# Rescheduling the per-group mixing pipeline in the first pass: the type-mean product, the V projection and the skip projection move to earlier pieces on the PE and vector engines

A Trainium2 kernel in raw Bass, reviewed for correctness before it was run.

## The reference

~~~python
import numpy as np
import jax
import jax.numpy as jnp
def _softmax(x, axis=-1):
    return jax.nn.softmax(x, axis=axis)
def _gelu(x):
    return jax.nn.gelu(x, approximate=True)
def _silu(x):
    return jax.nn.silu(x)
def _sigmoid(x):
    return jax.nn.sigmoid(x)
def _layernorm(x, axis=-1, eps=1e-05):
    m = jnp.mean(x, axis=axis, keepdims=True)
    v = jnp.var(x, axis=axis, keepdims=True)
    return (x - m) / jnp.sqrt(v + eps)
def _scatter_add(tgt, idx, src, axis=0):
    return tgt.at[idx].add(src)
def _segment_sum(src, seg, n):
    return jax.ops.segment_sum(src, seg, n)
kernel_name = 'mk_gps_d1_gnn_r8_f2d083'
def setup_inputs(seed: int=0):
    np.random.seed(seed)
    _w = jnp.asarray
    def _rec_inputs():
        import jax
        import jax.numpy as jnp
        _gk = jax.random.key(seed)
        x = -0.0003713 + 1 * jax.random.normal(jax.random.fold_in(_gk, 1), (6250, 256), jnp.float32)
        src = jax.random.randint(jax.random.fold_in(_gk, 2), (100000,), 0, 6250, jnp.int32)
        dst = jnp.minimum((6250 * jax.random.uniform(jax.random.fold_in(_gk, 3), (100000,)) ** 2.0).astype(jnp.int32), 49999)
        _o = jnp.argsort(dst, stable=True)
        src = src[_o]
        dst = dst[_o]
        edge_type_4 = jax.random.randint(jax.random.fold_in(_gk, 12), (100000,), 0, 4, jnp.int32)
        return (x, src, dst, edge_type_4)
    x, src, dst, edge_type_4 = _rec_inputs()
    def _L0_gnn_setup():
        import jax, jax.numpy as jnp
        import numpy as np
        N = 6250
        E = 100000
        IN = 256
        H = 4
        C = 64
        NUM_EDGE_TYPES = 4
        key = jax.random.key(seed)
        ks = jax.random.split(key, 12)
        s = 1.0 / np.sqrt(IN)
        return {'x': jax.random.normal(ks[0], (N, IN), jnp.float32), 'edge_index': jax.random.randint(ks[1], (2, E), 0, N, jnp.int64), 'edge_type_ids': jax.random.randint(ks[2], (E,), 0, NUM_EDGE_TYPES, jnp.int64), 'edge_emb': jax.random.normal(ks[3], (NUM_EDGE_TYPES, IN), jnp.float32), 'Wq': jax.random.uniform(ks[4], (IN, H * C), jnp.float32, -s, s), 'bq': jnp.zeros((H * C,), jnp.float32), 'Wk': jax.random.uniform(ks[5], (IN, H * C), jnp.float32, -s, s), 'bk': jnp.zeros((H * C,), jnp.float32), 'Wv': jax.random.uniform(ks[6], (IN, H * C), jnp.float32, -s, s), 'bv': jnp.zeros((H * C,), jnp.float32), 'Ws': jax.random.uniform(ks[7], (IN, H * C), jnp.float32, -s, s), 'bs': jnp.zeros((H * C,), jnp.float32)}
    _L0_gnn_all = _L0_gnn_setup()
    _L0_gnn_in = {k: v for k, v in _L0_gnn_all.items() if k in ('edge_emb', 'Wq', 'bq', 'Wk', 'bk', 'Wv', 'bv', 'Ws', 'bs')}
    del _L0_gnn_all
    def _L0_mix_setup():
        import jax, jax.numpy as jnp
        import numpy as np
        DIM = 256
        HEADS = 4
        HEAD_DIM = DIM // HEADS
        MLP_HIDDEN = DIM * 3
        B, N = (8, 512)
        EPS = 1e-05
        def _layernorm(x, g, b):
            mu = jnp.mean(x, axis=-1, keepdims=True)
            var = jnp.mean(jnp.square(x - mu), axis=-1, keepdims=True)
            return (x - mu) * jax.lax.rsqrt(var + EPS) * g + b
        key = jax.random.key(seed)
        ks = jax.random.split(key, 8)
        s = 0.02
        return {'x': jax.random.normal(ks[0], (B, N, DIM), dtype=jnp.float32), 'w_qkv': jax.random.normal(ks[1], (DIM, 3 * DIM), dtype=jnp.float32) * s, 'b_qkv': jnp.zeros((3 * DIM,), dtype=jnp.float32), 'norm_g': jnp.ones((DIM,), dtype=jnp.float32), 'norm_b': jnp.zeros((DIM,), dtype=jnp.float32), 'w_fc1': jax.random.normal(ks[2], (DIM, MLP_HIDDEN), dtype=jnp.float32) * s, 'b_fc1': jnp.zeros((MLP_HIDDEN,), dtype=jnp.float32), 'w_fc2': jax.random.normal(ks[3], (MLP_HIDDEN, DIM), dtype=jnp.float32) * s, 'b_fc2': jnp.zeros((DIM,), dtype=jnp.float32)}
    _L0_mix_all = _L0_mix_setup()
    _L0_mix_in = {k: v for k, v in _L0_mix_all.items() if k in ('w_qkv', 'b_qkv', 'norm_g', 'norm_b', 'w_fc1', 'b_fc1', 'w_fc2', 'b_fc2')}
    del _L0_mix_all
    def _L0_ffn_setup():
        import jax, jax.numpy as jnp
        import numpy as np
        BN_EPS = 0.001
        def _bn(h, g, b, m, v):
            return g * (h - m) * jax.lax.rsqrt(v + BN_EPS) + b
        key = jax.random.key(seed)
        ks = jax.random.split(key, 8)
        B, F, Df = (256, 64, 256)
        E, H, D = (8, 256, 256)
        s1 = 1.0 / np.sqrt(Df)
        s2 = 1.0 / np.sqrt(H)
        return {'x': jax.random.normal(ks[0], (B, F, Df), jnp.float32), 'Wr': jax.random.normal(ks[1], (Df, E), jnp.float32) * s1, 'br': jnp.zeros((E,), jnp.float32), 'W1': jax.random.normal(ks[2], (E, Df, H), jnp.float32) * s1, 'b1': jnp.zeros((E, H), jnp.float32), 'g1': jnp.ones((E, H), jnp.float32), 'be1': jnp.zeros((E, H), jnp.float32), 'm1': jnp.zeros((E, H), jnp.float32), 'v1': jnp.ones((E, H), jnp.float32), 'W2': jax.random.normal(ks[3], (E, H, H), jnp.float32) * s2, 'b2': jnp.zeros((E, H), jnp.float32), 'g2': jnp.ones((E, H), jnp.float32), 'be2': jnp.zeros((E, H), jnp.float32), 'm2': jnp.zeros((E, H), jnp.float32), 'v2': jnp.ones((E, H), jnp.float32), 'Wo': jax.random.normal(ks[4], (E, H, D), jnp.float32) * s2, 'bo': jnp.zeros((E, D), jnp.float32)}
    _L0_ffn_all = _L0_ffn_setup()
    _L0_ffn_in = {k: v for k, v in _L0_ffn_all.items() if k in ('Wr', 'br', 'W1', 'b1', 'g1', 'be1', 'm1', 'v1', 'W2', 'b2', 'g2', 'be2', 'm2', 'v2', 'Wo', 'bo')}
    del _L0_ffn_all
    return {'x': x, 'src': src, 'dst': dst, 'edge_type_4': edge_type_4, 'L0_gnn_edge_emb': _L0_gnn_in['edge_emb'], 'L0_gnn_Wq': _L0_gnn_in['Wq'], 'L0_gnn_bq': _L0_gnn_in['bq'], 'L0_gnn_Wk': _L0_gnn_in['Wk'], 'L0_gnn_bk': _L0_gnn_in['bk'], 'L0_gnn_Wv': _L0_gnn_in['Wv'], 'L0_gnn_bv': _L0_gnn_in['bv'], 'L0_gnn_Ws': _L0_gnn_in['Ws'], 'L0_gnn_bs': _L0_gnn_in['bs'], 'L0_mix_w_qkv': _L0_mix_in['w_qkv'], 'L0_mix_b_qkv': _L0_mix_in['b_qkv'], 'L0_mix_norm_g': _L0_mix_in['norm_g'], 'L0_mix_norm_b': _L0_mix_in['norm_b'], 'L0_mix_w_fc1': _L0_mix_in['w_fc1'], 'L0_mix_b_fc1': _L0_mix_in['b_fc1'], 'L0_mix_w_fc2': _L0_mix_in['w_fc2'], 'L0_mix_b_fc2': _L0_mix_in['b_fc2'], 'L0_ffn_Wr': _L0_ffn_in['Wr'], 'L0_ffn_br': _L0_ffn_in['br'], 'L0_ffn_W1': _L0_ffn_in['W1'], 'L0_ffn_b1': _L0_ffn_in['b1'], 'L0_ffn_g1': _L0_ffn_in['g1'], 'L0_ffn_be1': _L0_ffn_in['be1'], 'L0_ffn_m1': _L0_ffn_in['m1'], 'L0_ffn_v1': _L0_ffn_in['v1'], 'L0_ffn_W2': _L0_ffn_in['W2'], 'L0_ffn_b2': _L0_ffn_in['b2'], 'L0_ffn_g2': _L0_ffn_in['g2'], 'L0_ffn_be2': _L0_ffn_in['be2'], 'L0_ffn_m2': _L0_ffn_in['m2'], 'L0_ffn_v2': _L0_ffn_in['v2'], 'L0_ffn_Wo': _L0_ffn_in['Wo'], 'L0_ffn_bo': _L0_ffn_in['bo']}
def reference(x, src, dst, edge_type_4, L0_gnn_edge_emb, L0_gnn_Wq, L0_gnn_bq, L0_gnn_Wk, L0_gnn_bk, L0_gnn_Wv, L0_gnn_bv, L0_gnn_Ws, L0_gnn_bs, L0_mix_w_qkv, L0_mix_b_qkv, L0_mix_norm_g, L0_mix_norm_b, L0_mix_w_fc1, L0_mix_b_fc1, L0_mix_w_fc2, L0_mix_b_fc2, L0_ffn_Wr, L0_ffn_br, L0_ffn_W1, L0_ffn_b1, L0_ffn_g1, L0_ffn_be1, L0_ffn_m1, L0_ffn_v1, L0_ffn_W2, L0_ffn_b2, L0_ffn_g2, L0_ffn_be2, L0_ffn_m2, L0_ffn_v2, L0_ffn_Wo, L0_ffn_bo):
    import jax
    import jax.numpy as jnp
    def _L0_gnn_ref(x, edge_index, edge_type_ids, edge_emb, Wq, bq, Wk, bk, Wv, bv, Ws, bs):
        import jax, jax.numpy as jnp
        import numpy as np
        N = 6250
        E = 100000
        IN = 256
        H = 4
        C = 64
        NUM_EDGE_TYPES = 4
        src, dst = (edge_index[0], edge_index[1])
        ef = edge_emb[edge_type_ids]
        esum = jax.ops.segment_sum(ef, src, num_segments=N)
        cnt = jax.ops.segment_sum(jnp.ones((ef.shape[0], 1), ef.dtype), src, num_segments=N)
        x = x + esum / jnp.maximum(cnt, 1.0)
        q = (x @ Wq + bq).reshape(N, H, C)
        k = (x @ Wk + bk).reshape(N, H, C)
        v = (x @ Wv + bv).reshape(N, H, C)
        alpha = jnp.sum(q[dst] * k[src], axis=-1) / jnp.sqrt(jnp.float32(C))
        amax = jax.ops.segment_max(alpha, dst, num_segments=N)
        amax = jnp.where(jnp.isfinite(amax), amax, 0.0)
        a = jnp.exp(alpha - amax[dst])
        denom = jax.ops.segment_sum(a, dst, num_segments=N) + 1e-16
        wv = jax.ops.segment_sum(a[:, :, None] * v[src], dst, num_segments=N)
        out = wv / denom[:, :, None]
        return out.reshape(N, H * C) + (x @ Ws + bs)
    def _L0_mix_ref(x, w_qkv, b_qkv, norm_g, norm_b, w_fc1, b_fc1, w_fc2, b_fc2):
        import jax, jax.numpy as jnp
        import numpy as np
        DIM = 256
        HEADS = 4
        HEAD_DIM = DIM // HEADS
        MLP_HIDDEN = DIM * 3
        B, N = (8, 512)
        EPS = 1e-05
        def _layernorm(x, g, b):
            mu = jnp.mean(x, axis=-1, keepdims=True)
            var = jnp.mean(jnp.square(x - mu), axis=-1, keepdims=True)
            return (x - mu) * jax.lax.rsqrt(var + EPS) * g + b
        Bx, Nx, C = x.shape
        scale = HEAD_DIM ** (-0.5)
        qkv = (x @ w_qkv + b_qkv).reshape(Bx, Nx, 3, HEADS, HEAD_DIM)
        qkv = jnp.transpose(qkv, (2, 0, 3, 1, 4))
        q, k, v = (qkv[0], qkv[1], qkv[2])
        k = k * scale
        attn = jnp.einsum('bhnd,bhne->bhde', k, v)
        attn = jax.nn.softmax(attn, axis=-1)
        xf = jnp.einsum('bhde,bhne->bhnd', attn, q)
        xf = jnp.transpose(xf, (0, 2, 1, 3)).reshape(Bx, Nx, C)
        x = x + xf
        h = _layernorm(x, norm_g, norm_b)
        h = jax.nn.gelu(h @ w_fc1 + b_fc1, approximate=False) @ w_fc2 + b_fc2
        return x + h
    def _L0_ffn_ref(x, Wr, br, W1, b1, g1, be1, m1, v1, W2, b2, g2, be2, m2, v2, Wo, bo):
        import jax, jax.numpy as jnp
        import numpy as np
        BN_EPS = 0.001
        def _bn(h, g, b, m, v):
            return g * (h - m) * jax.lax.rsqrt(v + BN_EPS) + b
        feat = jnp.mean(x, axis=0)
        w = jax.nn.softmax(feat @ Wr + br, axis=-1)
        h = jnp.einsum('bfd,edh->bfeh', x, W1) + b1
        h = jax.nn.relu(_bn(h, g1, be1, m1, v1))
        h = jnp.einsum('bfeh,ehk->bfek', h, W2) + b2
        h = jax.nn.relu(_bn(h, g2, be2, m2, v2))
        y = jnp.einsum('bfeh,ehd->bfed', h, Wo) + bo
        return jnp.einsum('bfed,fe->bfd', y, w)
    edge_index = jnp.stack([src, dst])
    xn = _layernorm(x, axis=-1)
    x = x + _L0_gnn_ref(xn, edge_index, edge_type_4, L0_gnn_edge_emb, L0_gnn_Wq, L0_gnn_bq, L0_gnn_Wk, L0_gnn_bk, L0_gnn_Wv, L0_gnn_bv, L0_gnn_Ws, L0_gnn_bs) + _L0_mix_ref(xn[None], L0_mix_w_qkv, L0_mix_b_qkv, L0_mix_norm_g, L0_mix_norm_b, L0_mix_w_fc1, L0_mix_b_fc1, L0_mix_w_fc2, L0_mix_b_fc2)[0]
    x = x + _L0_ffn_ref(_layernorm(x, axis=-1)[None], L0_ffn_Wr, L0_ffn_br, L0_ffn_W1, L0_ffn_b1, L0_ffn_g1, L0_ffn_be1, L0_ffn_m1, L0_ffn_v1, L0_ffn_W2, L0_ffn_b2, L0_ffn_g2, L0_ffn_be2, L0_ffn_m2, L0_ffn_v2, L0_ffn_Wo, L0_ffn_bo)[0]
    return x
_drawn_inputs = setup_inputs
def setup_inputs(seed=0):
    import zlib
    import numpy as np
    out = dict(_drawn_inputs(seed))
    spreads = {'L0_gnn_bq': (0.0, 0.8),
     'L0_gnn_bk': (0.0, 0.8),
     'L0_gnn_bv': (0.0, 0.1),
     'L0_gnn_bs': (0.0, 0.1),
     'L0_mix_b_qkv': (0.0, 0.1),
     'L0_mix_norm_g': (1.0, 0.6),
     'L0_mix_norm_b': (0.0, 0.8),
     'L0_mix_b_fc1': (0.0, 0.593),
     'L0_mix_b_fc2': (0.0, 0.1),
     'L0_ffn_br': (0.0, 0.504),
     'L0_ffn_b1': (0.0, 0.678),
     'L0_ffn_g1': (1.0, 0.6),
     'L0_ffn_be1': (0.0, 0.688),
     'L0_ffn_m1': (0.0, 0.67),
     'L0_ffn_v1': (1.0, 0.6),
     'L0_ffn_b2': (0.0, 0.486),
     'L0_ffn_g2': (1.0, 0.6),
     'L0_ffn_be2': (0.0, 0.509),
     'L0_ffn_m2': (0.0, 0.497),
     'L0_ffn_v2': (1.0, 0.6),
     'L0_ffn_bo': (0.0, 0.36)}
    factors = {}
    for name, (base, spread) in spreads.items():
        noise = np.random.default_rng([zlib.crc32(name.encode()), seed]).standard_normal(out[name].shape)
        drawn = base * np.exp(spread * noise) if base else spread * noise
        out[name] = jnp.asarray(drawn.astype(out[name].dtype))
    for name, factor in factors.items():
        out[name] = (out[name] * factor).astype(out[name].dtype)
    return out
~~~

## The kernel before

This version passed the check below.

Parts that the change does not touch are left out, as marked.

~~~python
from contextlib import ExitStack
import concourse.bass as bass
from concourse import mybir
ALU = mybir.AluOpType
ACT = mybir.ActivationFunctionType
AX_X = mybir.AxisListType.X
F32 = mybir.dt.float32
BF16 = mybir.dt.bfloat16
F32R = mybir.dt.float32r
I32 = mybir.dt.int32
U32 = mybir.dt.uint32
P = 128
BIG_NEG = -1.0e30
FAR = 1 << 20
def ds(start, size):
    return bass.ds(start, size)
def gps_layer_kernel(nc, x, src, dst, etype, edge_emb, Wq, bq, Wk, bk, Wv, bv, Ws, bs,
                     w_qkv, b_qkv, norm_g, norm_b, w_fc1, b_fc1, w_fc2, b_fc2,
                     Wr, br, W1, b1, g1, be1, m1, v1, W2, b2, g2, be2, m2, v2, Wo, bo, out):
    N, D = x.shape
    E = src.shape[0]
    NTYPE = edge_emb.shape[0]
    H, C = 4, 64
    NW = -(-N // P)
    TAIL = N - (NW - 1) * P
    ET = -(-E // P)
    G = 8
    NS = -(-(ET + NW) // G) * G
    NB = -(-NS // P)
    NSP = NB * P
    NGR = NS // G
    AC = D + H
    HT = -(-ET // (2 * G)) * 2 * G
    NK = NW * NTYPE
    EPS = 1e-5
    MH = w_fc1.shape[1]
    NE = W1.shape[0]
    FE = E // P
    FB = FE // P
    FR = FE - FB * P
    EREST = E - FE * P
    TG = 4
    T2 = 2
    NG2 = (NW - 1) // T2
    WT = T2 * D
    NG = (NW - 1) // TG
    NM = MH // P
    NF = D // P
    PIECES = NGR // (NG + 1)
    assert NGR % 4 == 0 and NW % 7 == 0 and NW == NG * TG + 1 and NG % 2 == 0 and PIECES * (NG + 1) == NGR and PIECES == 8 and NE == 8 and NG2 % 2 == 0
    HG = G // 2
    NHF = 2 * NGR
    KV = 4
    HI = HT // (2 * G)
    HI1, HI2 = 9, (NW - 1) // 2
    CREDIT = 2
# ... lines 57 to 60 left out
    srcS = nc.dram_tensor("edges_src", [(ET + 1) * P], I32, kind="Internal").ap()
    dstS = nc.dram_tensor("edges_dst", [(ET + 1) * P], I32, kind="Internal").ap()
    srcT = nc.dram_tensor("sorted_src", [ET * P], I32, kind="Internal").ap()
    dstT = nc.dram_tensor("sorted_dst", [ET * P], I32, kind="Internal").ap()
    nextD = nc.dram_tensor("next_place", [NW * P], F32, kind="Internal").ap()
    downD = nc.dram_tensor("descents", [P], F32, kind="Internal").ap()
    relD = nc.dram_tensor("rel_rows", [NSP, P], BF16, kind="Internal").ap()
    xnD = nc.dram_tensor("xn_rows", [NW * P, D], F32, kind="Internal").ap()
    kD = nc.dram_tensor("k_rows", [NW * P, D], F32, kind="Internal").ap()
    vD = nc.dram_tensor("v_rows", [NW * P, D], F32, kind="Internal").ap()
    resD = nc.dram_tensor("res_rows", [NW * P, D], F32, kind="Internal").ap()
    with ExitStack() as ctx:
        def sb(name, shape, dt):
            return ctx.enter_context(nc.sbuf_tensor(name, shape, dt))
        sems = {}
        def sem(name):
            if name not in sems:
                sems[name] = ctx.enter_context(nc.semaphore(name))
# ... lines 79 to 99 left out
        RN, WN = 16 * NSP + 8, 9280
        rows = early.enter_context(nc.sbuf_tensor("rows", [P, RN], F32))
        sizes = (NSP * H, NSP, NSP, NSP, NSP, 8 * D, 6 * D, MH // P * D, 4 * D, 3 * D)
        edge_w = early.enter_context(nc.sbuf_tensor("edge_w", [P, sum(sizes)], F32))
# ... lines 104 to 114 left out
        work = early.enter_context(nc.sbuf_tensor("work", [P, WN], F32))
        early.close()
        WE = NE * NF * D
# ... lines 118 to 123 left out
        ps = ctx.enter_context(nc.psum_tensor("ps", [P, 8 * 512], F32))
# ... lines 125 to 147 left out
        OC = next(c for c in range(1000, 1, -1) if (E - 1) % c == 0)
        OR = (E - 1) // OC
# ... lines 150 to 176 left out
        MA = 2 * D // P
# ... lines 178 to 194 left out
        RW = H * NSP
# ... lines 196 to 264 left out
        def _(sp):
# ... lines 266 to 289 left out
            for b in range(NB):
                n = min(P, ET - b * P)
                sp.dma_start(last_i[0:n, b:b + 1], lastd[b * P:b * P + n, P - 1:P], allow_slow_non_contiguous=True).then_inc(sem("last_in"), 16)
            for i, w in enumerate((Wq, Wk, Wv, Ws)):
                sp.dma_start(w_gnn[:, :, i * D:(i + 1) * D], w.rearrange("(k p) n -> p k n", p=P)).then_inc(sem("w_in"), 16)
            sp.dma_start(w_mix[:, :, :], w_qkv.rearrange("(k p) n -> p k n", p=P)).then_inc(sem("w_in"), 16)
            for i, w in enumerate((bq, bk, bv, bs)):
                sp.dma_start(b_gnn[:, i * D:(i + 1) * D], w.rearrange("(a n) -> a n", a=1).partition_broadcast(P)).then_inc(sem("w_in"), 16)
            sp.dma_start(b_mix[:, :], b_qkv.rearrange("(a n) -> a n", a=1).partition_broadcast(P)).then_inc(sem("w_in"), 16)
            sp.dma_start(emb[:, :], edge_emb).then_inc(sem("w_in"), 16)
# ... lines 300 to 316 left out
            for i, (w, n) in enumerate(((norm_g, NF), (norm_b, NF), (b_fc1, NM))):
                sp.dma_start(a_row[NF * i:NF * i + n, :], w.rearrange("(k p) -> k p", p=P)).then_inc(sem("mix_in"), 16)
            sp.dma_start(b_gnn[:, 0:D], b_fc2.rearrange("(a n) -> a n", a=1).partition_broadcast(P)).then_inc(sem("mix_in"), 16)
            f1 = w_fc1.rearrange("(k p) n -> p k n", p=P)
            sp.dma_start(w_gnn[:, :, 0:MA * P], f1[:, :, 0:MA * P]).then_inc(sem("mix_in"), 16)
            sp.dma_start(w_f2[:, :, :], w_fc2.rearrange("(k p) n -> p k n", p=P)).then_inc(sem("mix_in"), 16)
            def rel_load(j, b):
                sp.wait_ge(sem("oh_made"), reuse(j, 2))
# ... lines 325 to 338 left out
            def v_store(g, n):
                sp.wait_ge(sem("v_sb"), done(g))
                sp.dma_start(tiles(vD, g, n), m_v[:, 0:n * D].rearrange("p (t d) -> p t d", d=D)).then_inc(sem("v_out"), 16)
            def pass1(g, b, n, nxt, before):
                for p in range(PIECES):
                    if not (isinstance(g, int) and g == NG) or p < PIECES - 2:
# ... lines 345 to 407 left out
        def _(pool):
            pool.iota(iota_s, pattern=[[1, NSP]], base=0, channel_multiplier=0, allow_small_or_imprecise_dtypes=True).then_inc(sem("iotas"), 1)
            pool.iota(iota_f[:, :], pattern=[[1, P]], base=0, channel_multiplier=0, allow_small_or_imprecise_dtypes=True).then_inc(sem("iotas"), 1)
            pool.iota(iota_p[:, :], pattern=[[0, 1]], base=0, channel_multiplier=1, allow_small_or_imprecise_dtypes=True).then_inc(sem("iotas"), 1)
            pool.iota(icol[:, 0:NB], pattern=[[P, NB]], base=0, channel_multiplier=1, allow_small_or_imprecise_dtypes=True).then_inc(sem("iotas"), 1)
            pool.memset(ident[:, :], 0.0).then_inc(sem("ident"), 1)
            pool.wait_ge(sem("ident"), 1)
            pool.affine_select(out=ident[:, :], in_=ident[:, :], compare_op=ALU.not_equal, fill=1.0,
                               base=0, pattern=[[-1, P]], channel_multiplier=1).then_inc(sem("ident"), 1)
            pool.memset(ones[:, :], 1.0).then_inc(sem("iotas"), 1)
            pool.wait_ge(sem("edges"), 80)
# ... lines 419 to 520 left out
            with pool.Fori(0, NGR // 4) as it:
                for b in range(4):
                    gather(it * 4 + b, b, kD)
            pool.wait_ge(sem("v_out"), (NG + 1) * 16)
            for b in range(4):
                gather(NGR + b, b, vD)
# ... lines 527 to 533 left out
        def _(act):
# ... lines 535 to 556 left out
            for c in range(0, NW, 8):
                n = min(8, NW - c) * P
                act.wait_ge(sem("r4T_ps"), c // 8 + 1)
                act.activation(r4T[:, c * P:c * P + n], ps[0:NTYPE, 1024 * (c // 8 % 2):1024 * (c // 8 % 2) + n], ACT.Copy).then_inc(sem("r4T_sb"), 1)
            def take(t, k):
                act.wait_ge(sem("xT_ps"), reuse(t, 2))
# ... lines 563 to 581 left out
            def mix(g, p, n):
                if p == 0:
# ... lines 584 to 586 left out
                    ins.then_inc(sem("m_T_sb"), 1)
                    act.activation(m_r4[:, 0:n * NTYPE], r4[:, ds(g * (TG * NTYPE), n * NTYPE)], ACT.Copy).then_inc(sem("m_r4_sb"), 1)
                if p == 1:
                    act.wait_ge(sem("m_rT_ps"), done(g))
                    act.activation(m_rT[:, 0:n * P], bank(4, 0, n * P)[0:NTYPE, :], ACT.Copy).then_inc(sem("m_rT_sb"), 1)
                    act.wait_ge(sem("m_var"), done(g))
                    act.activation(m_rs[:, 0:n], m_rs[:, 0:n], ACT.Sqrt).then_inc(sem("m_std"), 1)
                if p in (4, 5):
                    for i in range(NM // 2):
                        m = NM // 2 * (p - 4) + i
                        act.wait_ge(sem("fc1_ps"), done(g * NM + m))
                        act.activation(m_gT[:, m * TG * P:m * TG * P + n * P], bank(4 + m % 2, 0, n * P), ACT.Gelu,
                                       bias=m_col[:, 2 * NF + m:2 * NF + m + 1]).then_inc(sem("gelu"), 1)
# ... lines 600 to 676 left out
        def _(pe):
# ... lines 678 to 680 left out
            pe.wait_ge(sem("iotas"), 5)
            pe.wait_ge(sem("ident"), 2)
            def turn(rowsrc, first):
                for b in range(NB):
# ... lines 685 to 690 left out
            pe.matmul(bank(4, 0, NK), loh[0][:, 0:P], koh[0][:, 0:NK], start=True, stop=False, skip_group_check=True)
            pe.matmul(bank(4, 0, NK), loh[0][:, 0:P], koh[0][:, 0:NK], start=False, stop=False, skip_group_check=True).then_inc(sem("hist_zero"), 1)
            def tally(c, b):
                pe.wait_ge(sem("oneh"), done(c))
# ... lines 695 to 733 left out
            for c in range(0, NW, 8):
                if c >= 16:
                    pe.wait_ge(sem("r4T_sb"), c // 8 - 1)
                for t in range(c, min(NW, c + 8)):
                    last = pe.transpose(ps[0:NTYPE, 1024 * (c // 8 % 2) + (t - c) * P:1024 * (c // 8 % 2) + (t - c + 1) * P], r4[:, t * NTYPE:(t + 1) * NTYPE], ident[:, :])
                last.then_inc(sem("r4T_ps"), 1)
            pe.wait_ge(sem("r4T_sb"), -(-NW // 8))
            def turn_x(t, k):
                pe.wait_ge(sem("a_in"), done(t))
                pe.wait_ge(sem("xT_sb"), reuse(t, 2))
                for i in range(2):
                    o = bank(2 + k, i * P, (i + 1) * P)
                    pe.matmul(o, xs[k][:, i * P:(i + 1) * P], ident[:, :], start=True, stop=False)
                    last = pe.matmul(o, emb[:, i * P:(i + 1) * P], r4T[:, ds(t * P, P)], start=False, stop=True)
                last.then_inc(sem("xT_ps"), 1)
            def project(t, k):
                pe.wait_ge(sem("xT_sb"), done(t))
                pe.wait_ge(sem("qk_sb"), reuse(t, 2))
                for i in range(2):
                    last = pe.matmul(bank(4 + k), xT[k][:, i * P:(i + 1) * P], w_gnn[:, i, 0:2 * D], start=(i == 0), stop=(i == 1))
                last.then_inc(sem("qk_ps"), 1)
            turn_x(0, 0)
# ... lines 756 to 761 left out
            for i in range(2):
                last = pe.transpose(bank(6, i * P, (i + 1) * P)[0:1, :], g_G[:, i, D:D + 1], ident[:, :])
            last.then_inc(sem("att_ps"), 1)
            for i in range(2):
# ... lines 766 to 769 left out
            for i in range(2):
                for j in range(2):
                    pe.matmul(bank(4, i * D, (i + 1) * D), g_G[:, j, i * P:(i + 1) * P], w_mix[:, j, 2 * D:3 * D], start=(j == 0), stop=False)
                last = pe.matmul(bank(4, i * D, (i + 1) * D), g_s[:, i * P:(i + 1) * P], b_mix[0:1, 2 * D:3 * D], start=False, stop=True)
            last.then_inc(sem("att_ps"), 1)
            pe.wait_ge(sem("att_sb"), 3)
            for i in range(2):
                for a in range(2):
                    pe.matmul(bank(5, i * P, (i + 1) * P), w_mix[:, a, D + i * P:D + (i + 1) * P], g_U[:, a, i * P:(i + 1) * P], start=(a == 0), stop=False)
                last = pe.matmul(bank(5, i * P, (i + 1) * P), b_mix[0:1, D + i * P:D + (i + 1) * P], g_t[:, i * P:(i + 1) * P], start=False, stop=True)
            last.then_inc(sem("att_ps"), 1)
            pe.wait_ge(sem("att_sb"), 4)
            for a in range(2):
                for i in range(2):
                    last = pe.transpose(bank(2, (2 * i + a) * P, (2 * i + a + 1) * P), w_mix[:, a, i * P:(i + 1) * P], ident[:, :])
            for i in range(2):
                last = pe.transpose(bank(3, i * P, (i + 1) * P), b_mix[:, i * P:(i + 1) * P], ident[:, :])
            pe.wait_ge(sem("mix_in"), 96)
            n_ = 2 * NF + NM
            pe.transpose(bank(3, 2 * P, 2 * P + n_), a_row[0:n_, :], ident[0:n_, 0:n_]).then_inc(sem("att_ps"), 1)
            pe.wait_ge(sem("att_sb"), 5)
            for i in range(2):
                last = pe.transpose(bank(0, i * P, (i + 1) * P), a_bd[:, i * P:(i + 1) * P], ident[:, :])
            last.then_inc(sem("att_ps"), 1)
            pe.wait_ge(sem("att_sb"), 6)
            for i in range(2):
                for a in range(2):
                    pe.matmul(bank(1, a * D + i * P, a * D + (i + 1) * P), a_wT[:, (2 * i + a) * P:(2 * i + a + 1) * P], a_T[:, i * P:(i + 1) * P], start=True, stop=True)
                last = pe.matmul(bank(0, D + i * P, D + (i + 1) * P), a_bT[:, i * P:(i + 1) * P], a_T[:, i * P:(i + 1) * P], start=True, stop=True)
            last.then_inc(sem("att_ps"), 1)
            pe.wait_ge(sem("att_sb"), 7)
            pe.wait_ge(sem("qk_sb"), done(NW - 1))
            def mix(g, b, p, n):
                if p == 0:
                    pe.wait_ge(sem(f"mix_rows{b}"), (g - b) * 16 + 32)
                    pe.wait_ge(sem("gelu"), done(g * NM - 1))
                    for t in range(n):
                        for i in range(NF):
                            last = pe.transpose(bank(4 + i, t * P, (t + 1) * P), m_xn[b][:, t * D + i * P:t * D + (i + 1) * P], ident[:, :])
                    last.then_inc(sem("m_T_ps"), 1)
                if p == 1:
                    pe.wait_ge(sem("m_T_sb"), done(g))
                    pe.wait_ge(sem("m_out"), reuse(g, 1))
                    for t in range(n):
                        for i in range(NF):
                            last = pe.matmul(bank(6 + t // 2, t % 2 * D, (t % 2 + 1) * D), m_T[:, i * TG * P + t * P:i * TG * P + (t + 1) * P], w_qf[:, i, :], start=(i == 0), stop=(i == 1))
                    last.then_inc(sem("x1_ps"), 1)
                    pe.wait_ge(sem("m_r4_sb"), done(g))
                    for t in range(n):
                        last = pe.transpose(bank(4, t * P, (t + 1) * P)[0:NTYPE, :], m_r4[:, t * NTYPE:(t + 1) * NTYPE], ident[:, :])
                    last.then_inc(sem("m_rT_ps"), 1)
                if p == 2:
                    pe.wait_ge(sem("m_rT_sb"), done(g))
                    for i in range(NF):
                        last = pe.matmul(bank(4 + i, 0, n * P), emb[:, i * P:(i + 1) * P], m_rT[:, 0:n * P], start=True, stop=True)
                    last.then_inc(sem("m_pT_ps"), 1)
                if p == 3:
                    pe.wait_ge(sem("m_pT_sb"), done(g))
                    pe.wait_ge(sem("m_var"), done(g))
                    for t in range(n):
                        for i in range(NF):
                            last = pe.matmul(bank(6 + t // 2, t % 2 * D, (t % 2 + 1) * D), m_pT[:, i * TG * P + t * P:i * TG * P + (t + 1) * P],
                                             w_gnn[:, i, 2 * D:3 * D], start=(i == 0), stop=(i == 1))
                    last.then_inc(sem("v_ps"), 1)
                    pe.wait_ge(sem("m_z"), done(g))
                    for t in range(n):
                        for i in range(NF):
                            last = pe.transpose(bank(4 + i, t * P, (t + 1) * P), m_xn[b][:, t * D + i * P:t * D + (i + 1) * P], ident[:, :])
                    last.then_inc(sem("m_hT_ps"), 1)
                if p in (4, 5):
                    pe.wait_ge(sem("fc1_in"), 16)
                    pe.wait_ge(sem("m_hT_sb"), done(g))
                    for k in range(NM // 2):
                        m = NM // 2 * (p - 4) + k
                        if m >= 2:
                            pe.wait_ge(sem("gelu"), done(g * NM + (m - 2)))
                        for i in range(NF):
                            last = pe.matmul(bank(4 + m % 2, 0, n * P), w_f1(i, m), m_hT[:, i * TG * P:i * TG * P + n * P], start=(i == 0), stop=(i == 1))
                        last.then_inc(sem("fc1_ps"), 1)
                if p in (6, 7):
                    pe.wait_ge(sem("gelu"), done(g * NM + (NM - 1)))
                    pe.wait_ge(sem("v_sb"), done(g))
                    last = None
                    for t in range(2 * (p - 6), min(n, 2 * (p - 6) + 2)):
                        o = bank(6 + t // 2, t % 2 * D, (t % 2 + 1) * D)
                        for i in range(NF):
                            pe.matmul(o, m_pT[:, i * TG * P + t * P:i * TG * P + (t + 1) * P], w_gnn[:, i, 3 * D:4 * D], start=(i == 0), stop=False)
                        for m in range(NM):
                            last = pe.matmul(o, m_gT[:, m * TG * P + t * P:m * TG * P + (t + 1) * P], w_f2[:, m, :], start=False, stop=(m == NM - 1))
                    if p == 7 and last is not None or n == 1 and p == 6:
                        last.then_inc(sem("fc2_ps"), 1)
            def edges(j, b):
                _, win = nc.values_load_multi_w_load_instructions(wrow[0:1, ds(j * G, G)], engines=(pe.engine,), min_val=0, max_val=NW - 1)
                pe.wait_ge(sem("oh_made"), done(j))
                for h in range(2):
                    pe.wait_ge(sem("prod_made"), reuse(j * 2 + h, 2))
                    for g in range(4):
                        s = 4 * h + g
                        last = pe.matmul(ps[:, 1024 * h + 256 * g:1024 * h + 256 * (g + 1)], oh[b][:, s * P:(s + 1) * P],
                                         nodes[:, ds(win[s] * D, D)], start=True, stop=True)
                    last.then_inc(sem("qg_ps"), 1)
            def pass1(g, b, n):
                for p in range(PIECES):
                    mix(g, b, p, n)
                    if not (isinstance(g, int) and g == NG) or p < PIECES - 1:
                        edges(g * PIECES + (p + 1), (p + 1) % 2)
            edges(0, 0)
            with pe.Fori(0, NG // 2) as it:
                for b in range(2):
                    pass1(it * 2 + b, b, TG)
            pass1(NG, 0, 1)
            pe.wait_ge(sem("kv_used"), NHF + KV)
            pe.wait_ge(sem("alpha_pad"), 1)
            al = alpha[:, :].rearrange("p (s h) -> p h s", h=H)
            for h in range(H):
                for b in range(NB):
                    last = pe.transpose(ps[:, 1024 * h + b * P:1024 * h + (b + 1) * P], al[:, h, b * P:(b + 1) * P], ident[:, :])
                last.then_inc(sem("row_turn"), 1)
            pe.wait_ge(sem("seg_dve"), 1)
            for i in range(4):
                for b in range(NB):
                    last = pe.transpose(ps[0:H, 1024 * i + b * P:1024 * i + (b + 1) * P], ends[i][:, b * H:(b + 1) * H], ident[:, :])
            last.then_inc(sem("seg_ps"), 1)
            pe.wait_ge(sem("seg_dve"), 2)
            for i in range(2):
                for b in range(NB):
                    last = pe.transpose(bank(i, b * H, (b + 1) * H), carry[i][:, b * P:(b + 1) * P], ident[0:H, 0:H])
            last.then_inc(sem("seg_ps"), 1)
            pe.wait_ge(sem("ex_made"), 1)
            pe.wait_ge(sem("seg_dve"), 3)
            for h in range(H):
                for b in range(NB):
                    n = h * NB + b
                    last = pe.transpose(ps[:, 1024 * h + b * P:1024 * h + (b + 1) * P], atR[:, n * P:(n + 1) * P], ident[:, :])
                last.then_inc(sem("col_turn"), 1)
            pe.wait_ge(sem("ex_cols"), 1)
            pe.wait_ge(sem("slots_made"), 1)
            with pe.Fori(0, NHF // KV) as it:
                for b in range(KV):
# ... lines 909 to 911 left out
                    for g in range(HG):
                        pe.matmul(bank(4 * (b % 2) + g, 0, AC), zeros[:, 0:P], zeros, start=True, stop=False, skip_group_check=True)
                    pe.wait_ge(sem("oh2_made"), done(i))
                    pe.wait_ge(sem("ex_in"), done(i))
                    for g in range(HG):
                        last = pe.matmul(ps[:, ds(place[g] * 512 + 2048 * (b % 2), AC)], ohh[b][:, g * P:(g + 1) * P], kv[b][:, g, :],
                                         start=False, stop=False, skip_group_check=True)
                    last.then_inc(sem("agg_ps"), 1)
            pe.wait_ge(sem("exp_in"), 256)
            pe.wait_ge(sem("acc_made"), done(NHF - 1))
            for l in range(2):
                last = pe.transpose(bank(2, l * 80, (l + 1) * 80), e_prow[l][0:80, :], ident[0:80, 0:80])
            last.then_inc(sem("par_turn"), 1)
            def first_part(g, b, n, q):
                if q == 3:
                    pe.wait_ge(sem("f_z_made"), done(g))
                    pe.wait_ge(sem("y_init"), reuse(g, 1))
                    for t in range(n):
                        for i in range(NF):
                            last = pe.transpose(bank(6, i * T2 * P + t * P, i * T2 * P + (t + 1) * P), f_z[:, t * D + i * P:t * D + (i + 1) * P], ident[:, :])
                    last.then_inc(sem("f_T_ps"), 1)
                if q == 4:
# ... lines 934 to 938 left out
                if q == 6:
                    pe.wait_ge(sem("f_w_made"), done(g))
                    for t in range(n):
                        last = pe.transpose(bank(7, P + t * P, P + (t + 1) * P)[0:NE, :], f_w[b][:, t * NE:(t + 1) * NE], ident[:, :])
                    last.then_inc(sem("f_wT_ps"), 1)
                if q == 7:
                    pe.wait_ge(sem("f_wT_sb"), done(g))
                    for t in range(n):
                        last = pe.matmul(bank(6, t * D, (t + 1) * D), f_wT[:, t * P:(t + 1) * P], e_bo, start=True, stop=True)
                    last.then_inc(sem("bo_ps"), 1)
            PASSES = ((0, 0), (0, 1), (1, 0))
# ... lines 950 to 996 left out
        def _(dve):
# ... lines 998 to 1016 left out
            link(dve.tensor_copy(key_f, hi_i))
            dve.scalar_tensor_tensor(out=key_f, in0=key_f, scalar=float(NTYPE), in1=hy_i, op0=ALU.mult, op1=ALU.add).then_inc(sem("hist_rows"), 1)
            dve.wait_ge(sem("order_in"), 32)
            link(dve.tensor_tensor(o_gt, o_this, o_next, ALU.is_gt))
# ... lines 1021 to 1026 left out
            dve.wait_ge(sem("hist_T"), 2)
            dve.tensor_copy(keyC, ps[:, 6 * 512:6 * 512 + HT]).then_inc(sem("hist_cols"), 1)
            dve.wait_ge(sem("iotas"), 6)
            dve.wait_ge(sem("hist_cols"), 1)
# ... lines 1031 to 1093 left out
            dve.wait_ge(sem("step_T"), 2)
            dve.tensor_copy(srcC[:, :], ps[:, 1024:1024 + NSP]).then_inc(sem("srcC_made"), 1)
            dve.wait_ge(sem("srcC_made"), 1)
            dve.tensor_copy(relB, relR[:, :]).then_inc(sem("relB_made"), 1)
# ... lines 1098 to 1102 left out
            link(dve.tensor_copy(r4[:, :], bank(4, 0, NK)))
            r4v = r4[:, :].rearrange("p (w k) -> p w k", k=NTYPE)
            link(dve.tensor_reduce(count, r4v, AX_X, ALU.add))
            link(dve.tensor_scalar(count, count, 1.0, None, ALU.max))
            link(dve.reciprocal(count, count))
            dve.tensor_tensor(r4v, r4v, count.unsqueeze(2).broadcast_to([P, NW, NTYPE]), ALU.mult).then_inc(sem("r4_made"), 1)
            dve.wait_ge(sem("w_in"), 176)
            dve.wait_ge(sem("xn_stored"), 1)
            def evacuate(t, k):
                dve.wait_ge(sem("qk_ps"), done(t))
                dve.tensor_tensor(nodes[:, ds(t * D, D)], bank(4 + k, 0, D), b_gnn[:, 0:D], ALU.add)
                dve.wait_ge(sem("stored"), reuse(t, 2))
                dve.tensor_tensor(kS[k], bank(4 + k, D, 2 * D), b_gnn[:, D:2 * D], ALU.add).then_inc(sem("qk_sb"), 1)
            with dve.Fori(0, NW // 2) as it:
                for k in range(2):
# ... lines 1118 to 1150 left out
            dve.tensor_copy(a_bT, bank(3, 0, 2 * P))
            dve.tensor_copy(m_col[:, 0:2 * NF + NM], bank(3, 2 * P, 2 * P + 2 * NF + NM))
            dve.wait_ge(sem("att_ps"), 6)
            dve.tensor_copy(a_T, bank(0, 0, 2 * P)).then_inc(sem("att_sb"), 1)
# ... lines 1155 to 1159 left out
            dve.wait_ge(sem("mix_in"), 96)
            link(dve.tensor_tensor(b_gnn[:, 0:D], b_gnn[:, 0:D], b_gnn[:, 3 * D:4 * D], ALU.add))
            def chained(name, base):
                state = [0]
                def add(ins):
                    state[0] += 1
                    ins.then_inc(sem(name), 1)
                    dve.wait_ge(sem(name), base + state[0])
                return add, state
            def mix_out(g, b, n):
                dve.wait_ge(sem("fc2_ps"), done(g))
                dve.tensor_tensor(m_x1[:, 0:n * D], ps[:, 6 * 512:6 * 512 + n * D], m_x[b][:, 0:n * D], ALU.add).then_inc(sem("m_out"), 1)
            def mix(g, b, p, n, go, before):
                if p == 0 and before:
                    mix_out(g - 1, 1 - b, before)
                    if isinstance(g, int) and g == NG - 1:
                        dve.wait_ge(sem("m_out"), done(g - 1))
                        dve.memset(m_x[1 - b][:, 0:D], 0.0).then_inc(sem("m_x_zero"), 1)
                three = lambda t: t[:, 0:n * D].rearrange("p (t d) -> p t d", d=D)
                brow = lambda row: row.unsqueeze(1).broadcast_to([P, n, D])
                if p == 1:
                    dve.wait_ge(sem("x1_ps"), done(g))
                    dve.wait_ge(sem("res_stored"), reuse(g, 1))
                    go(dve.tensor_tensor(m_x1[:, 0:n * D], ps[:, 6 * 512:6 * 512 + n * D], m_xn[b][:, 0:n * D], ALU.add))
                    go(dve.tensor_tensor(three(m_x1), three(m_x1), brow(b_mix[:, 0:D]), ALU.add))
                    for t in range(n):
                        ins = dve.bn_stats(m_st[:, t * 6:(t + 1) * 6], m_x1[:, t * D:(t + 1) * D])
                    go(ins)
                    dve.memset(spare[:, 1:2], 0.0)
                    for t in range(n):
                        ins = dve.bn_aggr(m_mv[:, t * 2:(t + 1) * 2], m_st[:, t * 6:(t + 1) * 6])
                    go(ins)
                    dve.tensor_scalar(m_rs[:, 0:n], m_mv[:, 0:2 * n].rearrange("p (t c) -> p c t", c=2)[:, 1, :], EPS, None, ALU.add).then_inc(sem("m_var"), 1)
                if p == 2:
                    dve.wait_ge(sem("m_std"), done(g))
                    go(dve.reciprocal(m_rs[:, 0:n], m_rs[:, 0:n]))
                    for t in range(n):
                        ins = dve.tensor_scalar(m_xn[b][:, t * D:(t + 1) * D], m_x1[:, t * D:(t + 1) * D], m_mv[:, 2 * t:2 * t + 1], m_rs[:, t:t + 1], ALU.subtract, ALU.mult)
                    ins.then_inc(sem("m_z"), 1)
                    dve.wait_ge(sem(f"mix_rows{b}"), (g - b) * 16 + 32)
                    go(dve.tensor_tensor(m_x[b][:, 0:n * D], m_x[b][:, 0:n * D], m_x1[:, 0:n * D], ALU.add))
                    dve.wait_ge(sem("m_pT_ps"), done(g))
                    for i in range(NF):
                        ins = dve.tensor_tensor(m_pT[:, i * TG * P:i * TG * P + n * P], bank(4 + i, 0, n * P), m_T[:, i * TG * P:i * TG * P + n * P], ALU.add)
                    ins.then_inc(sem("m_pT_sb"), 1)
                if p == 3:
                    dve.wait_ge(sem("m_hT_ps"), done(g))
                    for i in range(NF):
                        ins = dve.tensor_scalar(m_hT[:, i * TG * P:i * TG * P + n * P], bank(4 + i, 0, n * P), m_col[:, i:i + 1], m_col[:, NF + i:NF + i + 1], ALU.mult, ALU.add)
                    ins.then_inc(sem("m_hT_sb"), 1)
                    if before:
                        dve.wait_ge(sem("v_out"), g * 16)
                    dve.wait_ge(sem("v_ps"), done(g))
                    dve.tensor_tensor(three(m_v), ps[:, 6 * 512:6 * 512 + n * D].rearrange("p (t d) -> p t d", d=D), brow(b_gnn[:, 2 * D:3 * D]),
                                      ALU.add).then_inc(sem("v_sb"), 1)
                if p == 4:
                    go(dve.tensor_tensor(three(m_x[b]), three(m_x[b]), brow(b_gnn[:, 0:D]), ALU.add))
            def take_idx(m, b):
                dve.tensor_copy(idx[b], srcC[:, ds(m * G, G)]).then_inc(sem("idx_made"), 1)
            take_idx(0, 0)
            take_idx(1, 1)
            def one_hots(j, b, m):
                dve.wait_ge(sem(f"relq_in{b}"), m * 16 + 16)
                dve.tensor_scalar(oh[b], relq[b], iota_p[:, 0:1], None, ALU.is_equal).then_inc(sem("oh_made"), 1)
            def scores(j, b, m):
                for h in range(2):
                    dve.wait_ge(sem(f"kv_in{2 * b + h}"), m * (16 * HG) + 16 * HG)
                    dve.wait_ge(sem("qg_ps"), done(j * 2 + h))
                    dve.tensor_tensor(kv[2 * b + h][:, :, 0:D], kv[2 * b + h][:, :, 0:D],
                                      ps[:, 1024 * h:1024 * (h + 1)].rearrange("p (g d) -> p g d", g=4), ALU.mult).then_inc(sem("prod_made"), 1)
                for h in range(2):
                    dve.wait_ge(sem("prod_made"), done(j * 2 + h))
                    dve.tensor_reduce(alpha[:, ds((j * 2 + h) * (4 * H), 4 * H)].rearrange("p (g h) -> p g h", g=HG),
                                      kv[2 * b + h][:, :, 0:D].rearrange("p g (h c) -> p g h c", c=C), AX_X, ALU.add).then_inc(sem("kv_used"), 1)
            def pass1(g, b, n, before=TG):
                go, state = chained("mchain", g * 7)
                for p in range(PIECES):
                    if not (isinstance(g, int) and g == NG) or p < PIECES - 1:
                        one_hots(g * PIECES + (p + 1), (p + 1) % 2, g * (PIECES // 2) + (p + 1) // 2)
                    if isinstance(g, int) and g == NG and p >= PIECES - 2:
                        take_idx(p + 2 - PIECES, (p + 2) % 4)
                    else:
                        take_idx(g * PIECES + (p + 2), (p + 2) % 4)
                    scores(g * PIECES + p, p % 2, g * (PIECES // 2) + p // 2)
                    mix(g, b, p, n, go, before)
                assert state[0] == 7
            one_hots(0, 0, 0)
            pass1(0, 0, TG, 0)
# ... lines 1248 to 1266 left out
            for h in range(H):
                dve.wait_ge(sem("row_turn"), h + 1)
                link(dve.scalar_tensor_tensor(out=atR[:, h * NSP:(h + 1) * NSP], in0=ps[:, 1024 * h:1024 * h + NSP], scalar=1.0 / C ** 0.5,
                                              in1=inv, op0=ALU.mult, op1=ALU.add))
            def scans():
# ... lines 1272 to 1287 left out
            for i in range(4):
                link(dve.tensor_copy(line(i), ps[0:H, 1024 * i:1024 * i + NSP]))
            Z = NSP - 1
            link(dve.memset(cont, 0.0))
# ... lines 1292 to 1334 left out
            def add_up(i, b):
# ... lines 1336 to 1339 left out
                acc = nodes[:, ds(base[0] * AC, HG * AC)].rearrange("p (s a) -> p s a", s=HG)
                dve.tensor_tensor(acc, acc, ps[:, 2048 * (b % 2):2048 * (b % 2 + 1)].rearrange("p (s a) -> p s a", s=HG)[:, :, 0:AC], ALU.add).then_inc(sem("acc_made"), 1)
            U = 2 * KV
            weigh(0, 0, 0)
# ... lines 1344 to 1371 left out
            def first_part(g, b, m, n, q, go):
# ... lines 1373 to 1413 left out
                if q == 7:
                    dve.wait_ge(sem("bo_ps"), done(g))
                    dve.tensor_tensor(y[:, 0:n * D], ps[:, 6 * 512:6 * 512 + n * D], y[:, 0:n * D], ALU.add).then_inc(sem("y_init"), 1)
            def lower(l, u, e, n):
                up, lo = [spread(t, n) for t in f_h[l][e % 2]]
# ... lines 1419 to 1463 left out
_INS = ['x', 'src', 'dst', 'edge_type_4', 'L0_gnn_edge_emb', 'L0_gnn_Wq', 'L0_gnn_bq', 'L0_gnn_Wk', 'L0_gnn_bk', 'L0_gnn_Wv',
# ... lines 1465 to 1468 left out
_OUTS = [((6250, 256), 'float32')]
def kernel(**inputs):
# ... lines 1471 to 1476 left out
    for name in _INS:
        a = _np.ascontiguousarray(inputs[name])
        arrays[f"in_{name}_dram"] = a
        args.append(nc.dram_tensor(f"in_{name}_dram", a.shape, _mybir.dt.from_np(a.dtype), kind="ExternalInput").ap())
    for i, (shape, dtype) in enumerate(_OUTS):
        dt = _mybir.dt.from_np(_np.dtype(dtype))
        args.append(nc.dram_tensor(f"out_{i}_dram", shape, dt, kind="ExternalOutput").ap())
# ... lines 1484 to 1488 left out
~~~

## The change

The mixing work that runs between the edge pieces is spread more evenly, so that the last pieces hold less PE work. The edge-type transpose moves ahead of the x1 products within piece 1, the `m_pT` product moves into piece 1, and the V projection and its evacuation into piece 2. The skip projection with `Ws` is issued in piece 3, once `m_v` has been read out of banks 6 and 7. Pieces 6 and 7 then only add the `w_fc2` products onto the partial sums already in PSUM.

~~~diff
--- before.py
+++ after.py
@@ -808,35 +808,40 @@
                             last = pe.transpose(bank(4 + i, t * P, (t + 1) * P), m_xn[b][:, t * D + i * P:t * D + (i + 1) * P], ident[:, :])
                     last.then_inc(sem("m_T_ps"), 1)
                 if p == 1:
                     pe.wait_ge(sem("m_T_sb"), done(g))
+                    pe.wait_ge(sem("m_r4_sb"), done(g))
+                    for t in range(n):
+                        last = pe.transpose(bank(4, t * P, (t + 1) * P)[0:NTYPE, :], m_r4[:, t * NTYPE:(t + 1) * NTYPE], ident[:, :])
+                    last.then_inc(sem("m_rT_ps"), 1)
                     pe.wait_ge(sem("m_out"), reuse(g, 1))
                     for t in range(n):
                         for i in range(NF):
                             last = pe.matmul(bank(6 + t // 2, t % 2 * D, (t % 2 + 1) * D), m_T[:, i * TG * P + t * P:i * TG * P + (t + 1) * P], w_qf[:, i, :], start=(i == 0), stop=(i == 1))
                     last.then_inc(sem("x1_ps"), 1)
-                    pe.wait_ge(sem("m_r4_sb"), done(g))
-                    for t in range(n):
-                        last = pe.transpose(bank(4, t * P, (t + 1) * P)[0:NTYPE, :], m_r4[:, t * NTYPE:(t + 1) * NTYPE], ident[:, :])
-                    last.then_inc(sem("m_rT_ps"), 1)
-                if p == 2:
                     pe.wait_ge(sem("m_rT_sb"), done(g))
                     for i in range(NF):
                         last = pe.matmul(bank(4 + i, 0, n * P), emb[:, i * P:(i + 1) * P], m_rT[:, 0:n * P], start=True, stop=True)
                     last.then_inc(sem("m_pT_ps"), 1)
-                if p == 3:
+                if p == 2:
                     pe.wait_ge(sem("m_pT_sb"), done(g))
                     pe.wait_ge(sem("m_var"), done(g))
                     for t in range(n):
                         for i in range(NF):
                             last = pe.matmul(bank(6 + t // 2, t % 2 * D, (t % 2 + 1) * D), m_pT[:, i * TG * P + t * P:i * TG * P + (t + 1) * P],
                                              w_gnn[:, i, 2 * D:3 * D], start=(i == 0), stop=(i == 1))
                     last.then_inc(sem("v_ps"), 1)
+                if p == 3:
                     pe.wait_ge(sem("m_z"), done(g))
                     for t in range(n):
                         for i in range(NF):
                             last = pe.transpose(bank(4 + i, t * P, (t + 1) * P), m_xn[b][:, t * D + i * P:t * D + (i + 1) * P], ident[:, :])
                     last.then_inc(sem("m_hT_ps"), 1)
+                    pe.wait_ge(sem("v_sb"), done(g))
+                    for t in range(n):
+                        for i in range(NF):
+                            pe.matmul(bank(6 + t // 2, t % 2 * D, (t % 2 + 1) * D), m_pT[:, i * TG * P + t * P:i * TG * P + (t + 1) * P],
+                                      w_gnn[:, i, 3 * D:4 * D], start=(i == 0), stop=False, skip_group_check=True)
                 if p in (4, 5):
                     pe.wait_ge(sem("fc1_in"), 16)
                     pe.wait_ge(sem("m_hT_sb"), done(g))
                     for k in range(NM // 2):
@@ -847,16 +852,13 @@
                             last = pe.matmul(bank(4 + m % 2, 0, n * P), w_f1(i, m), m_hT[:, i * TG * P:i * TG * P + n * P], start=(i == 0), stop=(i == 1))
                         last.then_inc(sem("fc1_ps"), 1)
                 if p in (6, 7):
                     pe.wait_ge(sem("gelu"), done(g * NM + (NM - 1)))
-                    pe.wait_ge(sem("v_sb"), done(g))
                     last = None
                     for t in range(2 * (p - 6), min(n, 2 * (p - 6) + 2)):
-                        o = bank(6 + t // 2, t % 2 * D, (t % 2 + 1) * D)
-                        for i in range(NF):
-                            pe.matmul(o, m_pT[:, i * TG * P + t * P:i * TG * P + (t + 1) * P], w_gnn[:, i, 3 * D:4 * D], start=(i == 0), stop=False)
                         for m in range(NM):
-                            last = pe.matmul(o, m_gT[:, m * TG * P + t * P:m * TG * P + (t + 1) * P], w_f2[:, m, :], start=False, stop=(m == NM - 1))
+                            last = pe.matmul(bank(6 + t // 2, t % 2 * D, (t % 2 + 1) * D), m_gT[:, m * TG * P + t * P:m * TG * P + (t + 1) * P], w_f2[:, m, :],
+                                             start=False, stop=(m == NM - 1), skip_group_check=True)
                     if p == 7 and last is not None or n == 1 and p == 6:
                         last.then_inc(sem("fc2_ps"), 1)
             def edges(j, b):
                 _, win = nc.values_load_multi_w_load_instructions(wrow[0:1, ds(j * G, G)], engines=(pe.engine,), min_val=0, max_val=NW - 1)
@@ -1189,30 +1191,30 @@
                     for t in range(n):
                         ins = dve.bn_aggr(m_mv[:, t * 2:(t + 1) * 2], m_st[:, t * 6:(t + 1) * 6])
                     go(ins)
                     dve.tensor_scalar(m_rs[:, 0:n], m_mv[:, 0:2 * n].rearrange("p (t c) -> p c t", c=2)[:, 1, :], EPS, None, ALU.add).then_inc(sem("m_var"), 1)
+                    dve.wait_ge(sem("m_pT_ps"), done(g))
+                    for i in range(NF):
+                        ins = dve.tensor_tensor(m_pT[:, i * TG * P:i * TG * P + n * P], bank(4 + i, 0, n * P), m_T[:, i * TG * P:i * TG * P + n * P], ALU.add)
+                    ins.then_inc(sem("m_pT_sb"), 1)
                 if p == 2:
                     dve.wait_ge(sem("m_std"), done(g))
                     go(dve.reciprocal(m_rs[:, 0:n], m_rs[:, 0:n]))
                     for t in range(n):
                         ins = dve.tensor_scalar(m_xn[b][:, t * D:(t + 1) * D], m_x1[:, t * D:(t + 1) * D], m_mv[:, 2 * t:2 * t + 1], m_rs[:, t:t + 1], ALU.subtract, ALU.mult)
                     ins.then_inc(sem("m_z"), 1)
                     dve.wait_ge(sem(f"mix_rows{b}"), (g - b) * 16 + 32)
                     go(dve.tensor_tensor(m_x[b][:, 0:n * D], m_x[b][:, 0:n * D], m_x1[:, 0:n * D], ALU.add))
-                    dve.wait_ge(sem("m_pT_ps"), done(g))
-                    for i in range(NF):
-                        ins = dve.tensor_tensor(m_pT[:, i * TG * P:i * TG * P + n * P], bank(4 + i, 0, n * P), m_T[:, i * TG * P:i * TG * P + n * P], ALU.add)
-                    ins.then_inc(sem("m_pT_sb"), 1)
+                    if before:
+                        dve.wait_ge(sem("v_out"), g * 16)
+                    dve.wait_ge(sem("v_ps"), done(g))
+                    dve.tensor_tensor(three(m_v), ps[:, 6 * 512:6 * 512 + n * D].rearrange("p (t d) -> p t d", d=D), brow(b_gnn[:, 2 * D:3 * D]),
+                                      ALU.add).then_inc(sem("v_sb"), 1)
                 if p == 3:
                     dve.wait_ge(sem("m_hT_ps"), done(g))
                     for i in range(NF):
                         ins = dve.tensor_scalar(m_hT[:, i * TG * P:i * TG * P + n * P], bank(4 + i, 0, n * P), m_col[:, i:i + 1], m_col[:, NF + i:NF + i + 1], ALU.mult, ALU.add)
                     ins.then_inc(sem("m_hT_sb"), 1)
-                    if before:
-                        dve.wait_ge(sem("v_out"), g * 16)
-                    dve.wait_ge(sem("v_ps"), done(g))
-                    dve.tensor_tensor(three(m_v), ps[:, 6 * 512:6 * 512 + n * D].rearrange("p (t d) -> p t d", d=D), brow(b_gnn[:, 2 * D:3 * D]),
-                                      ALU.add).then_inc(sem("v_sb"), 1)
                 if p == 4:
                     go(dve.tensor_tensor(three(m_x[b]), three(m_x[b]), brow(b_gnn[:, 0:D]), ALU.add))
             def take_idx(m, b):
                 dve.tensor_copy(idx[b], srcC[:, ds(m * G, G)]).then_inc(sem("idx_made"), 1)
~~~

## The check

The check is the build for the chip, then a run in the instruction-level simulator with its race detector on. The run must end, and the outputs must be finite and agree with the reference within bounds. The ways it can end:

A. it passes
B. a data race: two accesses to the same memory (SBUF, PSUM or DRAM) that nothing orders, a PSUM bank conflict among them
C. a semaphore race: a wait that different increments can meet, or an increment or clear that is not ordered with a wait and can change what the wait sees
D. deadlock or hang: instructions wait on each other for ever, whether the build finds the cycle, the simulator stops, or the run times out
E. NaN or inf turns up in an output or on the way
F. wrong values: finite, but they differ from the reference by more than the check allows
G. a read of memory that was never written or still holds another tile's data, or an access out of bounds
H. the build refuses the kernel: no space, an operand or instruction that the hardware rules do not allow, or a check of the builder such as low-precision accumulation
I. the chip stops the program with an error

## The review, before the run

**Banks 4 and 5.** The order is now m_T, rT, pT, hT, fc1.
- The rT transposes wait `m_T_sb` and `m_r4_sb`.
- The pT products wait `m_rT_sb`.
- The hT transposes follow `m_pT_sb`, waited in piece 2.
- fc1 waits `m_hT_sb`.

Each overwrite therefore follows the read before it. Safe.

**Banks 6 and 7, ordering.**
- x1 waits `m_out` of the previous group.
- v waits `m_var`, which DVE raises after it has read x1.
- The skip products wait `m_v` being made: `pe.wait_ge(sem("v_sb"), done(g))`.
- `mix_out` waits `fc2_ps`.

No engine reads these banks while PE writes them.

**SBUF buffers.**
- `m_pT` is rewritten in DVE piece 1 after `m_pT_ps` of this group. In PE order that lies after both readers of the previous group.
- `m_T` is reread by DVE before `m_pT_sb`. PE waits for that before it raises the next `m_T_ps`.
- `m_v` is still guarded by `dve.wait_ge(sem("v_out"), g * 16)`, with one store in flight.
- `m_xn[b]` takes z only after `x1_ps`, and `m_z` still guards the transposes.
- `v_sb` no longer implies `m_hT_ps`. This would matter only if a hidden SP load used `v_sb` to free `m_xn`. `m_x` needs `m_out` anyway, so that is unlikely.

**Deadlock.**
- PE piece 1 needs ACT pieces 0 and 1, and DVE piece 0.
- DVE piece 1 needs PE piece 1.
- PE piece 2 needs DVE piece 1, and DVE piece 2 needs PE piece 2.
- PE piece 3 needs DVE piece 2.
- ACT copies `m_rT` before it waits for `m_var`, so no cycle closes.

**Counts.** `go` is still called 4 + 2 + 1 = 7 times, as `assert state[0] == 7` requires. Every moved semaphore still rises once per group. In the tail (n = 1), `fc2_ps` comes from piece 6.

**Accumulation groups in banks 6 and 7: the least trusted place.** D = 256, so `bank(6 + t // 2, t % 2 * D, ...)` puts t = 0 and t = 1 in the two halves of bank 6, and t = 2 and t = 3 in bank 7. Each half is 1 KiB of a 2 KiB bank.

The old code finished one t completely (2 skip products, then NM = 6 fc2 products) before the next t issued its `start=True`. The new piece 3 opens all four groups with `start=(i == 0), stop=False` and leaves them open until pieces 6 and 7.

The Trainium skill, "PSUM — Partial Sum Buffer", states that a starting matmul clears the written-bits of the whole 2 KiB bank in the quadrants it writes. A later non-starting matmul overwrites wherever the bit is clear. In bank 6:
1. t = 0, i = 0 and 1: columns 0–255 hold x·Ws, bits set.
2. t = 1, i = 0, `start=True`: bits of all 512 columns are cleared, then 256–511 are set. The data of 0–255 stays.
3. Piece 6, t = 0, m = 0, `start=False`: bits of 0–255 are clear, so the x·Ws sum is overwritten. The products m = 1..5 then add onto fc2 alone.
4. t = 1 still has its bits and comes out right.

Bank 7 behaves the same for t = 2. With NG = 12 groups, 24 tiles of 128 rows, 3072 of 6250, lose their `Ws` term. The tail has one t and is right.

The added `skip_group_check=True` takes these matmuls out of the group check, so that check is not expected to refuse them. The x1 and v loops are safe because each t closes before the next one starts.

**Size.** `Ws` is uniform in ±1/16 over 256 inputs of roughly unit variance or more, so the lost term has a standard deviation near 0.6. It goes into the residual and then through the FFN. This is finite and far beyond rounding.

**Shapes and dtypes.** Operands and slices are those of the old code. No unwritten bytes are read.

Chances: A 4%, B 3%, C 1%, D 2%, E 1%, F 87%, G 1%, H 1%, I 0%.

Forecast: F

## The result

The version gave wrong values.

~~~text
output 0 (6250, 256): relative error 2.085e-01 (under 2e-2 is asked for); farthest at (2073, 60): 7.068700790405273 for 3.324894428253174
~~~

## The repair

A later version passed the same check. Against the failing version:

~~~diff
--- before.py
+++ after.py
@@ -834,19 +834,19 @@
                     pe.wait_ge(sem("m_z"), done(g))
                     for t in range(n):
                         for i in range(NF):
                             last = pe.transpose(bank(4 + i, t * P, (t + 1) * P), m_xn[b][:, t * D + i * P:t * D + (i + 1) * P], ident[:, :])
                     last.then_inc(sem("m_hT_ps"), 1)
                     pe.wait_ge(sem("v_sb"), done(g))
                     for t in range(n):
                         for i in range(NF):
                             pe.matmul(bank(6 + t // 2, t % 2 * D, (t % 2 + 1) * D), m_pT[:, i * TG * P + t * P:i * TG * P + (t + 1) * P],
-                                      w_gnn[:, i, 3 * D:4 * D], start=(i == 0), stop=False, skip_group_check=True)
+                                      w_gnn[:, i, 3 * D:4 * D], start=(i == 0 and t % 2 == 0), stop=False, skip_group_check=True)
                 if p in (4, 5):
                     pe.wait_ge(sem("fc1_in"), 16)
                     pe.wait_ge(sem("m_hT_sb"), done(g))
                     for k in range(NM // 2):
                         m = NM // 2 * (p - 4) + k
                         if m >= 2:
                             pe.wait_ge(sem("gelu"), done(g * NM + (m - 2)))
                         for i in range(NF):
                             last = pe.matmul(bank(4 + m % 2, 0, n * P), w_f1(i, m), m_hT[:, i * TG * P:i * TG * P + n * P], start=(i == 0), stop=(i == 1))
~~~

## Why

**The fault.** Piece 3 on the PE now issues the skip products of all tiles of a group back to back, with `w_gnn[:, i, 3 * D:4 * D], start=(i == 0), stop=False, skip_group_check=True)`. Their outputs are `bank(6 + t // 2, t % 2 * D, (t % 2 + 1) * D)`. With D = 256, tiles t = 0 and t = 1 share bank 6 and tiles t = 2 and t = 3 share bank 7, each taking half of the 512 fp32 columns.

None of these sums is finished in piece 3. Each is meant to stay open until pieces 6 and 7 add the six `w_fc2` products with `start=False`.

The Trainium skill, "PSUM — Partial Sum Buffer", says that a starting matmul clears the written-bits of the whole bank over the quadrants it writes, leaves the data, and that a later non-starting matmul overwrites wherever a bit is clear. In bank 6 this gives:

1. t = 0, i = 0 starts, and i = 1 adds. Columns 0–255 hold the full `Ws` product, with bits set.
2. t = 1, i = 0 starts. The bits of all 512 columns are cleared, and only 256–511 are set again.
3. In piece 6, t = 0, m = 0 finds clear bits at columns 0–255 and overwrites the `Ws` product. m = 1 to 5 add onto the MLP product alone.
4. t = 1 keeps its bits and comes out right.

Bank 7 repeats this for t = 2 and t = 3. NW = 49 gives NG = 12, so 24 tiles, or 3072 of 6250 rows, lose their `Ws` product. The tail group has one tile and is unaffected.

The old code ran, for each t, the two skip products and then all six MLP products before the next t issued its start. The clearing then hit only finished sums.

The message fits. Row 2073 lies in tile 16 (16 · 128 = 2048), which is t = 0 of group 4, one of the overwritten positions. The values are finite, and the relative error is 2.085e-01 against 2e-2.

**The repair.** One expression changes: `start=(i == 0 and t % 2 == 0)`. Of the skip products, only the first issued in each bank now starts. For t = 1, i = 0, the bits of columns 256–511 are clear from the start of t = 0, so the matmul overwrites stale data there and sets the bits. i = 1 adds. Columns 0–255 keep their bits, so piece 6 adds to them. t = 2 starts bank 7 in the same way, and the tail's t = 0 still starts.

Nothing else starts in banks 6 and 7 between piece 3 and piece 7. The fc1 products use banks 4 and 5, and the edge products use `ps` columns 0–2047, which are banks 0–3.

This cures the arithmetic and does not merely silence a check. `skip_group_check=True` was present in the failing version and remains.

The moved transpose, `m_pT` product, V projection and their DVE counterparts are unchanged by the repair, so they did not cause the failure.

**Not settled.** No run shows whether the group check would have objected without `skip_group_check=True`. The message does not say which of its two numbers is the kernel's, and no per-row error is shown.

## On a chip

Yes, the chip would give the same kind of wrong numbers and raise no error. The Trainium skill, "PSUM — Partial Sum Buffer", reports as measured on trn2 that a second starting matmul in the same bank and quadrant makes the first group's next matmul overwrite its partial sum. This kernel was not run on a chip in anything shown.

## The review in hindsight

The review was right. The deciding step was to put numbers into `bank(6 + t // 2, t % 2 * D, ...)`: it saw that two tiles share a bank, and that the new piece 3 "opens all four groups with `start=(i == 0), stop=False`", where the old loop closed each one first. It then followed the bits through the start of t = 1 and the first `w_fc2` matmul of t = 0.

Its prediction that t = 0 and t = 2 lose the term can be tested against the message: row 2073 is in tile 16, which is t = 0 of its group. It also separated the x1 and V loops, which use the same banks and the same start flags but close each t before the next, and the repair left both alone.

That the group check would not refuse these matmuls was an inference from the name `skip_group_check`. The run bore it out, since the failure came as wrong values and not as a refusal.

## What to carry to other kernels

When a reschedule leaves an accumulation open across other matmuls, list every `start=True` that falls in the same PSUM bank before the accumulation closes, whichever columns it writes. A start clears the written-bits of the whole bank on the quadrants it touches, so the neighbour's next `start=False` matmul overwrites instead of adding. Where groups with disjoint columns must be open together in the same bank and quadrants, let only the first matmul issued there start, and check that its output covers every quadrant that the later groups write. Treat a newly added `skip_group_check=True` as a reason to trace the flags by hand.
